# A change to a kernel

A Trainium2 kernel in raw Bass. Each change is traced through the code before it is run; then its result is given, and at the end why.

## The inputs

From the reference program:

~~~python
kernel_name = 'mk_perceiver_d2_seqx_r4_c846f5'
~~~

The reference program's inputs, by name, type and shape:

~~~text
x: float32 [4, 256, 256]
ctx_1024: float32 [4, 4096, 256]
L0_xattn_w_q: float32 [256, 256]
L0_xattn_b_q: float32 [256]
L0_xattn_w_k: float32 [256, 256]
L0_xattn_b_k: float32 [256]
L0_xattn_w_v: float32 [256, 256]
L0_xattn_b_v: float32 [256]
L0_xattn_w_o: float32 [256, 256]
L0_xattn_b_o: float32 [256]
L0_attn_Wqkv_w: float32 [768, 256]
L0_attn_Wqkv_b: float32 [768]
L0_attn_conv_w: float32 [256, 256, 3]
L0_attn_conv_b: float32 [256]
L0_attn_out_w: float32 [256, 256]
L0_attn_out_b: float32 [256]
L0_ffn_Wqkv: float32 [6, 256, 3072]
L0_ffn_q_scale: float32 [6, 64]
L0_ffn_k_scale: float32 [6, 64]
L0_ffn_Wo: float32 [6, 1024, 256]
L0_ffn_ln_g: float32 [6, 256]
L0_ffn_ln_b: float32 [6, 256]
L0_ffn_W1: float32 [6, 256, 1364]
L0_ffn_b1: float32 [6, 1364]
L0_ffn_W2: float32 [6, 682, 256]
L0_ffn_b2: float32 [6, 256]
L1_xattn_Wq: float32 [256, 256]
L1_xattn_Wk: float32 [256, 256]
L1_xattn_Wv: float32 [256, 256]
L1_xattn_Wo: float32 [256, 256]
L1_xattn_bo: float32 [256]
L1_attn_conv_w: float32 [256, 4]
L1_attn_Wq: float32 [256, 128]
L1_attn_Wkg: float32 [256, 128]
L1_attn_Wv: float32 [256, 256]
L1_attn_Wg: float32 [256, 256]
L1_attn_bg: float32 [256]
L1_attn_Wout: float32 [256, 256]
L1_attn_aug_balance: float32 [128]
L1_ffn_gate_w: float32 [64, 256]
L1_ffn_gate_bias: float32 [64]
L1_ffn_w_gate: float32 [64, 256, 128]
L1_ffn_w_up: float32 [64, 256, 128]
L1_ffn_w_down: float32 [64, 128, 256]
~~~

## The kernel

This version passes the check below. Parts that the changes do not touch are left out, as marked.

~~~python
from contextlib import ExitStack
import numpy as np
import concourse.bass as bass
from concourse import mybir
F32 = mybir.dt.float32
BF16 = mybir.dt.bfloat16
F32R = mybir.dt.float32r
ALU = mybir.AluOpType
ACT = mybir.ActivationFunctionType
AX = mybir.AxisListType
P = 128
B, S, D = 4, 256, 256
# ... lines 13 to 16 left out
SK = 4096
# ... lines 18 to 21 left out
        self.sem, self.step, self.base, self.n = sem, step, 0, 0
# ... lines 23 to 25 left out
class Waits:
    def __init__(self, engine):
        self.engine, self.passed = engine, {}
    def wait_ge(self, flow, n):
        value = flow.base + n * flow.step
        if n > 0 and self.passed.get(flow.sem.name, 0) < value:
            self.engine.wait_ge(flow.sem, value)
            self.passed[flow.sem.name] = value
class Core:
    def __init__(self, nc, ctx):
        self.nc, self.ctx, self.flows = nc, ctx, {}
    def flow(self, name, step=1):
# ... lines 38 to 42 left out
    def begin(self):
        for f in self.flows.values():
# ... lines 45 to 65 left out
def even(*jobs):
# ... lines 67 to 69 left out
    for tick in range(ticks):
        for n, (job, steps, late) in enumerate(jobs):
# ... lines 72 to 80 left out
def round_robin(*jobs):
    jobs = list(jobs)
    while jobs:
        for job in list(jobs):
# ... lines 85 to 87 left out
            else:
                yield got
# ... lines 90 to 129 left out
        self.var_ready, self.half = c.flow("var_ready"), c.flow("half")
# ... lines 131 to 158 left out
class Cross(Stage):
# ... lines 160 to 168 left out
    KT = KB // P
# ... lines 170 to 177 left out
    def __init__(self, c, name, ctx_t, wq, wk, wv, wo, bq, bk, bv, bo, kscratch, load=None):
        super().__init__(c)
        nc = c.nc
        self.ins = dict(ctx_t=ctx_t, wq=wq, wk=wk, wv=wv, wo=wo, bq=bq, bk=bk, bv=bv, bo=bo)
        self.kscratch, self.load = kscratch, load
        KB, KT, VW, NKB, CH = self.KB, self.KT, self.VW, self.NKB, self.CH
        with ExitStack() as ctx:
# ... lines 185 to 190 left out
            self.wq_sb, self.wo_sb = sb("wq", [P, KC, D]), sb("wo", [P, KC, D])
# ... lines 192 to 237 left out
        self.plan = self.steps()
        self.count_uses()
    def keys(self, i, mt):
        return [("key", i, mt, j) for j in range(self.KB // self.PC)]
    def filling(self):
        values = lambda i: [("value", i, t) for t in range(self.KT // 2)]
        out = self.keys(0, 1) + values(0)
        for i in range(1, self.ITEMS):
            out += self.keys(i, 0) + self.keys(i, 1) + values(i)
        return out
    def steps(self):
        out = [("weights",), ("ctx", 0), ("ctx", 1), ("split", 0), ("ones",), ("norm",)]
        keys = self.keys(0, 0)
        out += keys[0:1] + [("turn",), ("query", 0, 0), ("query", 0, 1), ("stack_q", 0), ("split", 1)]
        out += keys[1:2] + [("stack_k", 0), ("ctx", 2), ("ctx", 3), ("late",)]
# ... lines 253 to 255 left out
        for t in range(-self.LEAD, total + 20, 2):
# ... lines 257 to 259 left out
            if at == 0 and 0 <= quad + 1 < 4 * self.ITEMS:
                side.append(("max_rows", quad + 1))
            if at == 4 and 1 <= quad <= 4 * self.ITEMS:
                side.append(("gather", quad - 1))
            if t < 0 or at % 4 == 0:
                job = next(jobs, None)
                if job is not None:
                    side.append(job)
                    if job[0] == "value" and job[2] % 2 == 1:
                        m = 2 * (job[1] + 1) + job[2] // 2
                        if m < 2 * self.ITEMS:
                            side.append(("split", m))
                        if m + 2 < 2 * self.ITEMS:
                            side.append(("ctx", m + 2))
            b, at_b = divmod(t - 10, 12)
            if 0 <= b < B - 1 and at_b in (0, 4):
                side.append(("query", b + 1, at_b // 4))
            if 0 <= b < B - 1 and at_b == 8:
                side.append(("stack_q", b + 1))
            b, at_b = divmod(t - batch, batch)
            if 0 <= b < B:
                if at_b == 14:
                    side.append(("turn_out", b))
                if at_b == 18:
                    side.append(("project_out", b))
# ... lines 285 to 287 left out
            if second and top % 8 == 6:
                out.append(("place_max", top // 8))
            for n in (t - 2, t - 1):
                if 0 <= n < total:
                    out.append(("weigh", n))
            unit, at_u = divmod(t + 30, 16)
            if at_u == 0 and 1 <= unit < 2 * self.ITEMS:
                out.append(("stack_k", unit))
            if quad >= 2 and at == 2:
                b, kb = divmod((quad - 2) // 4, self.NKB)
                if kb == self.NKB - 1 and b < B:
                    out.append(("combine", b, (quad - 2) % 4))
        return out
    def count_uses(self):
        self.use, self.bank_of, self.away, self.before = {}, [], [], []
# ... lines 303 to 306 left out
        for step in self.plan:
# ... lines 308 to 313 left out
            if kind in ("key", "query"):
                self.chunk[step] = len(self.chunk)
            if kind not in ("key", "value", "query", "max", "gather", "max_rows", "turn_out", "project_out"):
                continue
            self.use[step] = len(self.away)
            engine = "dve" if kind in ("max", "project_out") else "act"
            for _ in range(2 if kind == "max" else 1):
# ... lines 321 to 323 left out
                else:
                    at = side % 4 if not done[0] else 2 + (kind not in ("key", "value"))
# ... lines 326 to 328 left out
                count[engine] += 1
                self.bank_of.append(bank)
                self.away.append((self.dve_out if engine == "dve" else self.act_out, count[engine]))
                self.before.append(last.get(at))
# ... lines 333 to 335 left out
    def split_of(self, step):
        n, width = self.chunk[step], self.PC if step[0] == "key" else S
# ... lines 338 to 343 left out
    def sp(self, sp):
        x, on, c = self, Waits(sp), self.c
        ins = x.ins
        for step in x.plan:
            kind, *a = step
            if kind == "weights":
                for j, w in enumerate(("wk", "wv")):
# ... lines 351 to 360 left out
            elif kind == "late":
# ... lines 362 to 366 left out
                sp.dma_start(x.wo_sb[:, :, :],
                             ins["wo"].rearrange("(k p) n -> p k n", p=P)).then_inc(*x.late_in.one())
# ... lines 369 to 382 left out
            elif kind == "key" or kind == "query":
                n = x.chunk[step]
                on.wait_ge(x.k_parts, 2 * n + 2)
                if kind == "key":
# ... lines 387 to 393 left out
            elif kind == "stack_q":
# ... lines 395 to 397 left out
                for mt in range(2):
                    for j, part in enumerate(x.QUERY_PART):
# ... lines 400 to 406 left out
            elif kind == "stack_k":
# ... lines 408 to 413 left out
                for j in range(x.KB // x.PC):
                    x.staged(on, ("key", unit // 2, unit % 2, j))
                for j, part in enumerate(x.KEY_PART):
# ... lines 417 to 434 left out
    def pool(self, pool):
# ... lines 436 to 441 left out
        for step in x.plan:
            kind, *a = step
            if kind == "split":
# ... lines 445 to 454 left out
            elif kind == "key" or kind == "query":
# ... lines 456 to 481 left out
    def act(self, act):
        x, on = self, Waits(act)
        DH = x.DH
        for step in x.plan:
# ... lines 486 to 492 left out
            elif kind == "split":
# ... lines 494 to 497 left out
            elif kind == "turn":
                turn_act(act, on, x.xt, x.banks, x.turned, x.xt_act)
            elif kind == "key" or kind == "query":
# ... lines 501 to 504 left out
                src = bank[:, 0:x.PC if kind == "key" else S]
                if kind == "key" and x.ins["bk"] is not None:
# ... lines 507 to 569 left out
    def dve(self, dve):
        x, on, c = self, Waits(dve), self.c
        DH, VW, NKB = x.DH, x.VW, x.NKB
        for step in x.plan:
# ... lines 574 to 582 left out
            elif kind == "norm":
# ... lines 584 to 586 left out
            elif kind == "split":
# ... lines 588 to 595 left out
            elif kind == "turn":
# ... lines 597 to 677 left out
    def pe(self, pe):
        x, on, c = self, Waits(pe), self.c
        KT, NKB = x.KT, x.NKB
        for step in x.plan:
# ... lines 682 to 692 left out
            if kind == "turn":
# ... lines 694 to 705 left out
            elif kind == "key":
# ... lines 707 to 809 left out
class Attention:
    LAG = 3
    def __init__(self, c, name, ctx, banks, n_pt, at_once, rounds, skip):
# ... lines 813 to 815 left out
        self.keys, self.first, self.off = (P, 2 * P - skip), (0, skip), (0, P)
        self.width, self.n_pt, self.step = sum(self.keys), n_pt, P // at_once
# ... lines 818 to 828 left out
    def steps(self, n0, heads):
        full = []
        for i in range(len(heads) + self.LAG + 1):
            out = []
            if i < len(heads):
                out.append(("front", n0 + i, *heads[i]))
            if 0 <= i - 1 < len(heads):
                out.append(("divide", n0 + i - 1, *heads[i - 1]))
            if 0 <= i - self.LAG < len(heads):
                if len(full) == self.at_once + 1:
                    out.append(("apply", full[0][0], full[0][1], tuple(h for _, _, h in full[:-1])))
                    full = full[-1:]
                n = n0 + i - self.LAG
                full.append((n, *heads[i - self.LAG]))
                out.append(("turn", n, *heads[i - self.LAG]))
            if i == len(heads) + self.LAG:
                out.append(("apply", full[0][0], full[0][1], tuple(h for _, _, h in full)))
            yield out
    def pe_step(self, pe, on, st, step):
        kind, n, b, h = step
        NS = len(self.s_banks)
        if kind == "front":
# ... lines 851 to 853 left out
            for q in range(2):
                mm = pe.matmul(s[:, self.off[q]:self.off[q] + self.keys[q]], st.q_of(b, h, q),
                               st.k_of(b, h, self.first[q], self.keys[q]), start=False, stop=(q == 1))
            mm.then_inc(*self.s_full.one())
        elif kind == "turn":
# ... lines 859 to 868 left out
        elif kind == "apply":
# ... lines 870 to 874 left out
            for first, cols, keys, kt in ((True, slice(0, 2 * P), slice(0, 2 * P), 0),
                                          (False, slice(P, 2 * P), slice(2 * P, 3 * P), 1)):
                for j, head in enumerate(heads):
                    mm = pe.matmul(self.o_bank[self.step * j:self.step * j + self.step, cols],
                                   st.v_of(b, kt, head), self.pt[:, (n + j) % self.n_pt, keys],
# ... lines 880 to 882 left out
    def dve_step(self, dve, on, st, step):
        kind, n, b, h = step
        t3 = self.stat[:, n % 5, :, :]
        if kind == "front":
# ... lines 887 to 890 left out
            for q in range(2):
                dve.tensor_reduce(t3[:, 0, q:q + 1], s[:, self.off[q]:self.off[q] + self.keys[q]], AX.X,
# ... lines 893 to 900 left out
        elif kind == "divide":
# ... lines 902 to 906 left out
    def pool_step(self, pool, on, st, step):
        kind, n, b, h = step
        if kind == "divide":
# ... lines 910 to 913 left out
    def act_step(self, act, on, st, step):
        kind, n, b, h = step
        t3 = self.stat[:, n % 5, :, :]
        if kind == "front":
# ... lines 918 to 920 left out
            for q in range(2):
                at = slice(self.off[q], self.off[q] + self.keys[q])
# ... lines 923 to 925 left out
        elif kind == "turn":
# ... lines 927 to 931 left out
        elif kind == "apply":
# ... lines 933 to 936 left out
class Conv(Stage):
# ... lines 938 to 942 left out
    def __init__(self, c, g):
# ... lines 944 to 946 left out
        with ExitStack() as ctx:
            def sb(n, shape, dt=F32):
                return ctx.enter_context(nc.sbuf_tensor(f"ca_{n}", shape, dt))
            self.wq, self.wk, self.wo = (sb(n, [P, KC, D]) for n in ("wq", "wk", "wo"))
# ... lines 951 to 974 left out
    def projections(self):
# ... lines 976 to 981 left out
        for n, (kind, a) in enumerate(out):
            dve += 4 if kind == "q" else 1
            act += 4 if kind == "q" else 0
            yield kind, a, n, (n + 4) % 8, dve, act
# ... lines 986 to 998 left out
    def sp(self, sp):
        g = self.g
        for dst, src in ((self.wq, "ca_wq"), (self.wk, "ca_wk"), (self.wv, "ca_wv"), (self.wo, "ca_wo")):
# ... lines 1002 to 1009 left out
    def pool(self, pool):
        on = Waits(pool)
        for i, b in enumerate((0, S + 1)):
# ... lines 1013 to 1034 left out
        for kind, a, n, bank, _, _ in self.projections():
# ... lines 1036 to 1042 left out
        for step in self.steps[0]:
# ... lines 1044 to 1051 left out
        for step in self.steps[1]:
# ... lines 1053 to 1062 left out
        for kind, a, n, bank, _, _ in self.projections():
# ... lines 1064 to 1077 left out
        for step in self.steps[0]:
# ... lines 1079 to 1086 left out
        for step in self.steps[1]:
# ... lines 1088 to 1097 left out
    def pe(self, pe):
# ... lines 1099 to 1102 left out
        for kind, a, n, bank, _, _ in uses:
# ... lines 1104 to 1123 left out
        for step in self.steps[0]:
# ... lines 1125 to 1136 left out
                                   self.cc[:, kk, b, t:t + S], start=(i == 0), stop=(i == 3 * self.G - 1))
                mm.then_inc(*self.cv_full.one())
        on.wait_ge(self.cv_dve, 4 * self.G * B)
        on.wait_ge(self.cv_act, 4 * self.G * B)
        for step in self.steps[1]:
            self.at.pe_step(pe, on, self, step)
        on.wait_ge(self.at.o_out, 2 * self.G * B)
        for t in range(NT):
            b, qt = divmod(t, 2)
            on.wait_ge(self.x_chain, 4 * (t - 2) + 1)
            for kk in range(self.G):
                mm = pe.matmul(self.banks[6 + t % 2][:, 0:D], self.cc[:, kk, b, 1 + qt * P:1 + (qt + 1) * P],
                               self.wo[:, kk, :], start=(kk == 0), stop=(kk == self.G - 1))
            mm.then_inc(*self.out_full.one())
def conv_attention(c, g):
    c.run(Conv(c, g))
    c.begin()
DEPTH = 6
WINDOW = 64
LH = 64
INNER = H * LH
FF = int(D * 4 * 2 / 3)
FC = -(-FF // P)
FFP = FC * P
# ... lines 1161 to 1167 stand in the diff
        self.p = ctx.enter_context(nc.sbuf_tensor(f"{name}_p", [P, 2 * self.NP, self.WIDTH], F32))
        self.pt = ctx.enter_context(nc.sbuf_tensor(f"{name}_pt", [P, 4, 3 * P], F32))
        self.stat = ctx.enter_context(nc.sbuf_tensor(f"{name}_stat", [P, self.NP, 4, 2, 2], F32))
        f = c.flow
        self.s_full, self.max_done, self.exp_done = f("at_s_full"), f("at_max_done"), f("at_exp_done")
        self.div_dve, self.div_pool = f("at_div_dve"), f("at_div_pool")
        self.t_full, self.t_out = f("at_t_full"), f("at_t_out")
        self.pv_done, self.o_out = f("at_pv_done"), f("at_o_out")
    def scores(self, n):
        return self.s_banks[n % 3]
    def pe_front(self, pe, on, st, p):
        for odd in range(2):
            on.wait_ge(self.exp_done, 2 * (2 * p + odd - 3) + 2)
            pe.matmul(self.scores(2 * p + odd)[:, 0:2 * self.BLOCK], self.c.ident_bf[:, :], st.mask[:, :],
                      start=True, stop=False)
        j, hp = divmod(p, H // 2)
        for q in range(2):
            for odd in range(2):
                rows = slice(64 * odd, 64 * odd + 64)
                at = slice(self.BLOCK * q, self.BLOCK * q + self.KEYS[q])
                mm = pe.matmul(self.scores(2 * p + odd)[:, at], st.q[rows, j % 2, hp, q * P:(q + 1) * P],
                               st.kt[rows, j % 2, hp, self.FIRST[q]:self.FIRST[q] + self.KEYS[q]],
                               start=False, stop=(q == 1))
                if q == 1:
                    mm.then_inc(*self.s_full.one())
    def dve_front(self, dve, on, st, p):
        t = self.stat[:, p % self.NP, :, :, :]
        on.wait_ge(self.div_dve, 2 * (p - self.NP) + 2)
        on.wait_ge(self.div_pool, p - self.NP + 1)
# ... lines 1197 to 1205 left out
    def act_front(self, act, on, st, p):
        t = self.stat[:, p % self.NP, :, :, :]
        on.wait_ge(self.max_done, 3 * p + 3)
        on.wait_ge(self.t_full, 2 * (p - self.NP) + 2)
        for odd in range(2):
            n = 2 * p + odd
            for q in range(2):
                act.activation(self.p[:, n % (2 * self.NP), P * q:P * q + self.KEYS[q]],
# ... lines 1214 to 1216 left out
    def weights(self, p, q):
        lo = 2 * (p % self.NP)
        return (self.p[:, lo:lo + 2, P * q:P * q + self.KEYS[q]],
                self.stat[:, p % self.NP, 3, :, q:q + 1].to_broadcast([P, 2, self.KEYS[q]]))
    def dve_divide(self, dve, on, p):
        t = self.stat[:, p % self.NP, :, :, :]
# ... lines 1223 to 1230 left out
        pool.tensor_tensor(w, w, rec, ALU.mult).then_inc(*self.div_pool.one())
    def pe_turn(self, pe, on, n):
        on.wait_ge(self.div_dve, 2 * (n // 2) + 2)
        on.wait_ge(self.div_pool, n // 2 + 1)
        on.wait_ge(self.t_out, n)
        src = self.p[:, n % (2 * self.NP), :]
        pe.transpose(self.t_bank[:, 0:P], src[:, 0:P], self.c.ident[:, :])
        pe.matmul(self.t_bank[WINDOW:P, P:2 * P], src[:, P:P + WINDOW], self.c.ident[:, :],
                  start=True, stop=True)
        pe.transpose(self.t_bank[:, 2 * P:3 * P], src[:, P + WINDOW:self.WIDTH],
                     self.c.ident[:, :]).then_inc(*self.t_full.one())
    def act_turn(self, act, on, n):
        on.wait_ge(self.t_full, n + 1)
        on.wait_ge(self.pv_done, (n - 4) // 2 + 1)
        act.activation(self.pt[:, n % 4, :], self.t_bank[:, 0:3 * P], ACT.Copy).then_inc(*self.t_out.one())
    def pe_apply(self, pe, on, st, p):
        on.wait_ge(self.t_out, 2 * p + 2)
        on.wait_ge(self.o_out, p)
        hp = p % (H // 2)
        for kt, cols, keys in ((0, slice(0, 2 * P), slice(0, 2 * P)), (1, slice(P, 2 * P), slice(2 * P, 3 * P))):
            for odd in range(2):
                mm = pe.matmul(self.o_bank[64 * odd:64 * odd + 64, cols],
                               st.v[:, kt, (2 * hp + odd) * LH:(2 * hp + odd + 1) * LH],
                               self.pt[:, (2 * p + odd) % 4, keys], start=(kt == 0), stop=(kt == 1))
# ... lines 1255 to 1260 stand in the diff
        super().__init__(c)
        nc, self.g, HP = c.nc, g, self.HP
        with ExitStack() as ctx:
            def sb(n, shape, dt=F32):
                return ctx.enter_context(nc.sbuf_tensor(f"lt_{n}", shape, dt))
            self.wqk, self.wval = sb("wqk", [P, 2, KC, 2 * INNER], F32R), sb("wval", [P, 2, KC, INNER], F32R)
            self.raw = sb("raw", [P, 2, KC, self.CW])
            self.wo, self.w1, self.w2 = sb("wo", [P, HP, D]), sb("w1", [P, KC, 2 * FFP]), sb("w2", [P, FC, D])
            self.scl, self.rot = sb("scl", [P, 2, 4, LH]), sb("rot", [P, 4, 2, LH])
            self.tab = sb("tab", [P, 2, 4, 2, LH])
            self.b2 = sb("b2", [P, 2, D])
            self.ffc, self.lnc = sb("ffc", [P, DEPTH, 2, FC]), sb("lnc", [P, DEPTH, 2, KC])
            self.mask = sb("mask", [P, 2 * Band.BLOCK], BF16)
            self.xs, self.xt = sb("xs", [P, 2, 2, P]), sb("xt", [P, 2, 2, KC, S], F32R)
            self.r_qk = sb("r_qk", [P, 2, INNER])
            self.t_sq, self.t_rot = sb("t_sq", [P, 2, 512]), sb("t_rot", [P, 2, 512])
            self.nrm, self.rq = sb("nrm", [P, 2, 3, H]), sb("rq", [P, 2, H, 2])
            self.q, self.kt = sb("q", [P, 2, HP, S]), sb("kt", [P, 2, HP, S])
            self.v = sb("v", [P, 2, INNER])
            self.ot = sb("ot", [P, HP, S])
            self.fs, self.ft = sb("fs", [P, 2, D]), sb("ft", [P, KC, S])
            self.fst, self.fmv, self.frs = sb("fst", [P, 2, 6]), sb("fmv", [P, 2, 2]), sb("frs", [P, 2, 2])
            self.gl, self.u = sb("gl", [P, 2, S]), sb("u", [P, FC, S])
            self.banks = [ctx.enter_context(nc.psum_tensor(f"lt_bank{i}", [P, 512], F32)) for i in range(8)]
            self.at = Band(c, "lt", ctx, self.banks[0:3], self.banks[4], self.banks[3])
        f, d = c.flow, c.dma_flow
        self.park_out, self.park_in, self.small_in = d("lt_park_out"), d("lt_park_in"), d("lt_small_in")
        self.mask_in, self.mask_ready = d("mask_in"), f("mask_ready")
        self.wq_in = [d("lt_wq_in0"), d("lt_wq_in1")]
        self.wb_in = [d(f"lt_w{n}_in") for n in ("o", "1", "2")]
        self.raw_in, self.w_high, self.w_low = [d("lt_raw_in0"), d("lt_raw_in1")], f("w_high"), f("w_low")
        self.x_high = f("lt_x_high")
        self.xs_in, self.fs_in = [d("lt_xs_in0"), d("lt_xs_in1")], d("lt_fs_in")
        self.zeros, self.bank_zero = f("lt_zeros"), f("lt_bank_zero")
        self.normed, self.tab_done = f("normed"), f("lt_tab_done")
        self.gen_full, self.gen_free = f("lt_gen_full"), [f(f"lt_gen_free{i}") for i in range(3)]
        self.rot_done, self.rot_add, self.sum_done = f("lt_rot_done"), f("lt_rot_add"), f("lt_sum_done")
        self.sum_max, self.rnorm, self.rq_done = f("lt_sum_max"), f("lt_rnorm"), f("lt_rq_done")
        self.k_scaled, self.fs_zero, self.f_chain = f("lt_k_scaled"), f("lt_fs_zero"), f("chain")
        self.f_var, self.f_rstd, self.f_scaled = f("lt_f_var"), f("lt_f_rstd"), f("lt_f_scaled")
        self.gelu_done, self.fin = f("lt_gelu_done"), f("lt_fin")
        self.x_chain, self.var_ready = f("x_chain"), f("var_ready")
# ... lines 1303 to 1310 stand in the diff
        put = self.plan.append
        put(("load_front", 0))
        put(("raw", 0))
        put(("raw", 1))
        for b in range(2):
            put(("shift", 0, b))
        put(("load_mask",))
        put(("tables", 0))
        for n in range(self.CHUNKS):
            put(("split", n))
            if n + 2 < self.CHUNKS:
                put(("raw", n + 2))
        for n in range(3):
            put(("load_back", 0, n))
        put(("features", 0, 0))
        put(("shift", 0, 2))
        jobs = [(l, b) for l in range(DEPTH) for b in range(B)]
        for n in range(len(jobs) + 2):
            parts = [(part(*jobs[n - lag]), steps, late) for lag, (part, steps, late) in
                     enumerate(((self.front, 20, 0), (self.back, 39, 0), (self.gated, 17, 0.1)))
                     if 0 <= n - lag < len(jobs)]
            even(*parts)
    def front(self, l, b):
        put = self.plan.append
        if b == 2 and l + 1 < DEPTH:
            put(("load_front", l + 1))
        if b == 3 and l + 1 < DEPTH:
            put(("tables", l + 1))
        first, more = self.CHUNKS * (l + 1), b == B - 1 and l + 1 < DEPTH
        if more:
            put(("raw", first))
            put(("raw", first + 1))
        yield ()
# ... lines 1344 to 1352 stand in the diff
                yield ()
        def weights(n):
            if more:
                for i in (n, n + 1):
                    put(("split", first + i))
                    put(("raw", first + i + 2))
# ... lines 1359 to 1371 stand in the diff
            put(("features", l2, b2))
            if l2 == 0 and b2 + 2 < B:
                put(("shift", 0, b2 + 2))
        yield from turn(1, 1)
    def back(self, l, b):
        put, j = self.plan.append, self.job(l, b)
        p0 = self.HP * j
        put(("attend", p0))
        yield ()
        for tile in range(2):
# ... lines 1382 to 1402 stand in the diff
        if b == B - 1 and l + 1 < DEPTH:
            put(("load_back", l + 1, 0))
    def gated(self, l, b):
        put = self.plan.append
        put(("fs", l, b))
        yield ()
        yield ()
        yield ()
        put(("f_stats", l, b))
        yield ()
        yield ()
        put(("f_scale", l, b))
        yield ()
        put(("ft", l, b))
        yield ()
        for mc in range(0, FC, 2):
            put(("w1", l, b, mc))
            put(("w1", l, b, mc + 1))
            put(("gate", l, b, mc))
            yield ()
        if b == B - 1 and l + 1 < DEPTH:
            put(("load_back", l + 1, 1))
        for tile in range(2):
            put(("w2", l, b, tile))
            yield ()
        if b == B - 1 and l + 1 < DEPTH:
            put(("load_back", l + 1, 2))
        if l + 1 < DEPTH:
            put(("shift", l + 1, b))
    def scale_of(self, p):
        j, hp = divmod(p, self.HP)
        return self.rq[:, j % 2, 2 * hp:2 * hp + 2, :]
    def chunk(self, n):
        l, i = divmod(n, self.CHUNKS)
        src = self.g("lt_wqkv")[l].rearrange("(k p) n -> p k n", p=P)[:, :, i * self.CW:(i + 1) * self.CW]
        if i < 4:
            return src, self.wqk[:, :, :, i * self.CW:(i + 1) * self.CW], ("proj", l - 1, B - 1, 1, i // 2, i % 2)
        i -= 4
        return src, self.wval[:, :, :, i * self.CW:(i + 1) * self.CW], ("values", l - 1, B - 1, 1, i)
# ... lines 1442 to 1451 left out
    def sp(self, sp):
# ... lines 1453 to 1458 left out
        for dst, src in ((self.ffc, "lt_ffc"), (self.lnc, "lt_lnc")):
            sp.dma_start(dst[:, :, :, :], g(src).rearrange("p (a b c) -> p a b c", a=DEPTH,
                                                           b=2)).then_inc(*self.small_in.one())
        for step in self.plan:
# ... lines 1463 to 1475 left out
            elif kind == "load_back":
                l, n = a
                dst, src = ((self.wo, "lt_wo"), (self.w1, "lt_w1"), (self.w2, "lt_w2"))[n]
                last = (("wo", l - 1, B - 1, 1), ("w1", l - 1, B - 1, FC - 1), ("w2", l - 1, B - 1, 1))[n]
# ... lines 1480 to 1484 left out
                sp.dma_start(self.at.p[:, 0, :], g("band")).then_inc(*self.mask_in.one())
            elif kind == "shift":
                l, b = a
                j = self.job(l, b)
                self.y_wait(on, l, b)
                on.wait_ge(self.zeros, 1)
                if j >= 2:
                    on.wait_ge(self.gen_full, self.use["features", *divmod(j - 2, B)] + 1)
                xs = self.xs[:, j % 2, :, :]
                sp.dma_start(xs[1:P, :, :], y[0:P - 1, 2 * b:2 * b + 2, P:D]).then_inc(*self.xs_in[j % 2].one())
                sp.dma_start(xs[0:1, 1, :], y[P - 1:P, 2 * b, P:D]).then_inc(*self.xs_in[j % 2].one())
            elif kind == "fs":
                l, b = a
                j = self.job(l, b)
                for tile in range(2):
                    on.wait_ge(*self.freed(("wo", l, b, tile)))
                if j:
                    on.wait_ge(self.gen_full, self.use["ft", *divmod(j - 1, B)] + 1)
                fs = self.fs
                sp.dma_start(fs[:, :, 0:P], y[:, 2 * b:2 * b + 2, 0:P]).then_inc(*self.fs_in.one())
                sp.dma_start(fs[1:P, :, P:D], y[0:P - 1, 2 * b:2 * b + 2, P:D]).then_inc(*self.fs_in.one())
                sp.dma_start(fs[0:1, 1, P:D], y[P - 1:P, 2 * b, P:D]).then_inc(*self.fs_in.one())
        on.wait_ge(self.gen_full, self.use["wo", DEPTH - 1, B - 1, 1] + 1)
        sp.dma_start(self.ot[:, :, :], c.parked).then_inc(*self.park_in.one())
# ... lines 1509 to 1515 stand in the diff
                pn = 4 * self.job(l, b) + 2 * tile + sec
                t = (2 * pn + half) % 2
                on.wait_ge(self.rot_done, 3 * (2 * pn + half) + 3)
                out = self.r_qk[:, pn % 2, half * 512:(half + 1) * 512]
                pool.tensor_tensor(out, out, self.t_rot[:, t, :], ALU.add).then_inc(*self.rot_add.one())
            elif kind == "norm":
                l, b, tile, sec = a
                j = self.job(l, b)
                pn = 4 * j + 2 * tile + sec
                n = self.nrm[:, pn % 2, :, :]
                on.wait_ge(self.sum_max, pn + 1)
                pool.tensor_tensor(n[:, 2, :], n[:, 1, :], c.minus_half[:, 0:H],
                                   ALU.pow).then_inc(*self.rnorm.one())
                if sec == 0:
                    on.wait_ge(self.rnorm, pn + 1)
                    on.wait_ge(self.at.exp_done, 2 * H * (j - 1))
                    pool.tensor_scalar(self.rq[:, j % 2, :, tile], n[:, 2, :], 8.0, None,
                                       ALU.mult).then_inc(*self.rq_done.one())
            elif kind == "divide":
                self.at.pool_divide(pool, on, a[0])
            elif kind == "f_stats":
                j = self.job(*a)
                on.wait_ge(self.f_var, j + 1)
                pool.tensor_tensor(self.frs[:, 1, :], self.frs[:, 0, :], c.minus_half[:, 0:2],
                                   ALU.pow).then_inc(*self.f_rstd.one())
# ... lines 1541 to 1547 stand in the diff
                j, bank = self.job(l, b), self.bank(step)
                par, free = j % 2, self.freed(step)[0]
            if kind == "features":
                on.wait_ge(self.gen_full, self.use[step] + 1)
                act.activation(self.xt[:, par, 0, :, :], bank[:, :].rearrange("p (k s) -> p k s", k=KC),
                               ACT.Copy).then_inc(*self.x_high.one())
            elif kind == "split":
                n, = a
                _, parts, last = self.chunk(n)
                on.wait_ge(self.raw_in[n % 2], n // 2 + 1)
                if n >= self.CHUNKS:
                    on.wait_ge(self.gen_full, self.use[last] + 1)
                act.activation(parts[:, 0, :, :], self.raw[:, n % 2, :, :],
                               ACT.Copy).then_inc(*self.w_high.one())
            elif kind == "proj":
                tile, sec, half = a[2:]
                tn = 2 * (4 * j + 2 * tile + sec) + half
                on.wait_ge(self.rot_done, 3 * tn + 3)
                on.wait_ge(self.sum_done, tn - 1)
                act.activation(self.t_sq[:, tn % 2, :].rearrange("p (h d) -> p h d", d=LH),
                               bank[:, :].rearrange("p (h d) -> p h d", d=LH),
                               ACT.Square).then_inc(*free.one())
            elif kind == "turn":
                tile, sec, half = a[2:]
                src = bank[:, :].rearrange("p (j t) -> p j t", j=4)
# ... lines 1573 to 1575 left out
                out = self.kt if sec else self.q
                act.activation(out[:, par, hs, ts], src, ACT.Copy).then_inc(*free.one())
            elif kind == "values":
                tile, half = a[2:]
                on.wait_ge(self.gen_full, self.use[step] + 1)
                on.wait_ge(self.at.pv_done, self.HP * j)
                act.activation(self.v[:, tile, half * 512:(half + 1) * 512], bank[:, :],
                               ACT.Copy).then_inc(*free.one())
            elif kind == "attend":
                self.at.act_front(act, on, self, a[0])
            elif kind == "set_keys":
                self.at.act_turn(act, on, a[0])
            elif kind == "apply":
                p, = a
                j, hp = divmod(p, self.HP)
                on.wait_ge(self.at.pv_done, p + 1)
                if j:
                    on.wait_ge(self.gen_full, self.use["wo", *divmod(j - 1, B), 1] + 1)
                act.activation(self.ot[:, hp, :], self.at.o_bank[:, 0:S], ACT.Copy).then_inc(*self.at.o_out.one())
            elif kind == "gate":
                l, b, mc = a
                on.wait_ge(self.small_in, 3)
                on.wait_ge(self.gen_full, self.use["w1", l, b, mc + 1] + 1)
                for m in (mc, mc + 1):
                    n = FC * self.job(l, b) + m
                    if n >= 2:
                        lb, mo = divmod(n - 2, FC)
                        on.wait_ge(*self.freed(("w1", *divmod(lb, B), mo)))
                    act.activation(self.gl[:, n % 2, :], self.bank(("w1", l, b, m))[:, S:2 * S], ACT.Gelu,
                                   bias=self.ffc[:, l, 1, m:m + 1]).then_inc(*self.gelu_done.one())
    def dve(self, dve):
# ... lines 1607 to 1613 stand in the diff
                for q in range(2):
                    at, keys = self.at.BLOCK * q, self.at.KEYS[q]
                    dve.tensor_copy(self.mask[:, at:at + keys],
                                    self.at.p[:, 0, P * q:P * q + keys]).then_inc(*self.mask_ready.one())
                dve.memset(self.mask[:, P:self.at.BLOCK], NEG).then_inc(*self.mask_ready.one())
                dve.memset(self.at.t_bank[:, :], 0.0).then_inc(*self.bank_zero.one())
            elif kind == "split":
                n, = a
                _, parts, _ = self.chunk(n)
                on.wait_ge(self.w_high, n + 1)
                dve.tensor_tensor(parts[:, 1, :, :], self.raw[:, n % 2, :, :], parts[:, 0, :, :].bitcast(F32),
                                  ALU.subtract).then_inc(*self.w_low.one())
            elif kind == "features":
                l, b = a
                j = self.job(l, b)
                on.wait_ge(self.x_high, j + 1)
                dve.tensor_tensor(self.xt[:, j % 2, 1, :, :],
                                  self.bank(step)[:, :].rearrange("p (k s) -> p k s", k=KC),
                                  self.xt[:, j % 2, 0, :, :].bitcast(F32),
                                  ALU.subtract).then_inc(*self.freed(step)[0].one())
            elif kind == "tables":
                l, = a
                i = l % 2
                on.wait_ge(self.wq_in[i], 2 * (l // 2 + 1))
# ... lines 1638 to 1642 left out
            elif kind == "proj":
                l, b, tile, sec, half = a
                pn, bank = 4 * self.job(l, b) + 2 * tile + sec, self.bank(step)
# ... lines 1646 to 1649 left out
                def table(j, lo, hi):
                    return (self.tab[:, l % 2, 2 * sec + j, tile:tile + 1, lo:hi]
# ... lines 1652 to 1654 left out
                if pn >= 2:
                    jo, ts = divmod(pn - 2, 4)
                    on.wait_ge(self.gen_full, self.use["turn", *divmod(jo, B), *divmod(ts, 2), 1] + 1)
# ... lines 1658 to 1663 left out
            elif kind == "sumsq":
                l, b, tile, sec, half = a
                pn = 4 * self.job(l, b) + 2 * tile + sec
                on.wait_ge(*self.freed(("proj", *a)))
                if sec == 0:
# ... lines 1669 to 1674 left out
            elif kind == "norm":
                l, b, tile, sec = a
                pn = 4 * self.job(l, b) + 2 * tile + sec
# ... lines 1678 to 1680 left out
            elif kind == "scale_k":
# ... lines 1682 to 1688 left out
            elif kind == "attend":
                on.wait_ge(self.rq_done, 2 * (a[0] // self.HP) + 2)
                self.at.dve_front(dve, on, self, a[0])
            elif kind == "divide":
                self.at.dve_divide(dve, on, a[0])
            elif kind == "wo":
# ... lines 1695 to 1699 left out
            elif kind == "fs":
                j = self.job(*a)
                if j:
                    on.wait_ge(self.gen_full, self.use["ft", *divmod(j - 1, B)] + 1)
                dve.memset(self.fs[0:1, 0, P:D], 0.0).then_inc(*self.fs_zero.one())
            elif kind == "f_stats":
# ... lines 1706 to 1708 left out
                for q in range(2):
                    dve.bn_stats(self.fst[:, q, :], self.fs[:, q, :]).then_inc(*self.f_chain.one())
# ... lines 1711 to 1715 left out
            elif kind == "f_scale":
                on.wait_ge(self.f_rstd, self.job(*a) + 1)
                for q in range(2):
                    dve.tensor_scalar(self.fs[:, q, :], self.fs[:, q, :], self.fmv[:, q, 0:1],
                                      self.frs[:, 1, q:q + 1], ALU.subtract,
                                      ALU.mult).then_inc(*self.f_scaled.one())
            elif kind == "ft":
# ... lines 1723 to 1726 left out
                if j:
                    on.wait_ge(self.gen_full, self.use["w1", *divmod(j - 1, B), FC - 1] + 1)
                for k in range(KC):
                    fx = dve.tensor_scalar(self.ft[:, k, :], self.bank(step)[:, k * S:(k + 1) * S],
# ... lines 1731 to 1733 left out
            elif kind == "gate":
                l, b, mc = a
                j = self.job(l, b)
                if j:
                    on.wait_ge(self.gen_full, self.use["w2", *divmod(j - 1, B), 1] + 1)
                for m in (mc, mc + 1):
                    n, at = FC * j + m, ("w1", l, b, m)
# ... lines 1741 to 1744 left out
            elif kind == "w2":
# ... lines 1746 to 1754 left out
        for t in range(NT):
            on.wait_ge(self.fin, 2 * self.job(DEPTH - 1, t // 2) + 2)
# ... lines 1757 to 1760 left out
    def pe(self, pe):
# ... lines 1762 to 1764 left out
        for step in self.plan:
# ... lines 1766 to 1771 left out
            if kind == "features":
# ... lines 1773 to 1780 left out
            elif kind == "proj":
                tile, sec, half = a[2:]
                col = sec * INNER + half * 512
                on.wait_ge(*self.freed(("features", l, b)))
                on.wait_ge(self.w_low, self.CHUNKS * l + 2 * sec + half + 1)
# ... lines 1786 to 1793 left out
            elif kind == "turn":
                tile, sec, half = a[2:]
                pn = 4 * j + 2 * tile + sec
                if sec == 0:
# ... lines 1798 to 1805 left out
            elif kind == "values":
                tile, half = a[2:]
                on.wait_ge(*self.freed(("features", l, b)))
                on.wait_ge(self.w_low, self.CHUNKS * l + 4 + half + 1)
# ... lines 1810 to 1817 left out
            elif kind == "attend":
                p, = a
                j, hp = divmod(p, self.HP)
                if hp == 0:
                    l, b = divmod(j, B)
                    for tile in range(2):
                        for sec in range(2):
                            for half in range(2):
                                on.wait_ge(*self.freed(("turn", l, b, tile, sec, half)))
                self.at.pe_front(pe, on, self, p)
            elif kind == "set_keys":
                self.at.pe_turn(pe, on, a[0])
            elif kind == "apply":
                p, = a
                j, hp = divmod(p, self.HP)
                if hp == 0:
                    for tile in range(2):
                        for half in range(2):
                            on.wait_ge(*self.freed(("values", *divmod(j, B), tile, half)))
                self.at.pe_apply(pe, on, self, p)
            elif kind == "wo":
                tile, = a[2:]
                on.wait_ge(self.at.o_out, self.HP * (j + 1))
                on.wait_ge(self.wb_in[0], l + 1)
                for k in range(self.HP):
                    mm = pe.matmul(bank[:, 0:D], self.ot[:, k, tile * P:(tile + 1) * P], self.wo[:, k, :],
                                   start=(k == 0), stop=(k == self.HP - 1))
                mm.then_inc(*self.gen_full.one())
            elif kind == "ft":
                on.wait_ge(self.f_scaled, 2 * j + 2)
                for k in range(KC):
                    for q in range(2):
                        tr = pe.transpose(bank[:, (2 * k + q) * P:(2 * k + q + 1) * P],
                                          self.fs[:, q, k * P:(k + 1) * P], c.ident[:, :])
                tr.then_inc(*self.gen_full.one())
            elif kind == "w1":
                m, = a[2:]
                on.wait_ge(*self.freed(("ft", l, b)))
                on.wait_ge(self.wb_in[1], l + 1)
                for gate in (1, 0):
                    for k in range(KC):
                        mm = pe.matmul(bank[:, gate * S:(gate + 1) * S],
                                       self.w1[:, k, gate * FFP + m * P:gate * FFP + (m + 1) * P],
                                       self.ft[:, k, :], start=(k == 0), stop=(k == KC - 1))
                mm.then_inc(*self.gen_full.one())
            elif kind == "w2":
                tile, = a[2:]
                for m in range(FC):
                    on.wait_ge(*self.freed(("w1", l, b, m)))
                on.wait_ge(self.wb_in[2], l + 1)
                for k in range(FC):
                    mm = pe.matmul(bank[:, 0:D], self.u[:, k, tile * P:(tile + 1) * P], self.w2[:, k, :],
# ... lines 1870 to 2103 left out
class Experts(Stage):
# ... lines 2105 to 2107 left out
    def __init__(self, c, g):
# ... lines 2109 to 2143 left out
        self.plan = even((choice, self.CHOICE, 0), (first, self.AHEAD, 0))
        for u in range(self.AHEAD, units):
            self.plan += [("up", u), ("down", u - self.AHEAD)]
        self.plan += [("down", u) for u in range(units - self.AHEAD, units)]
    def sp(self, sp):
# ... lines 2149 to 2153 left out
        for e in range(EXPERTS):
# ... lines 2155 to 2157 left out
            for j, src in enumerate(("moe_wg", "moe_wu")):
# ... lines 2159 to 2161 left out
    def pool(self, pool):
        on = Waits(pool)
        for k, flow in enumerate((self.xt_dve, self.xt_act)):
# ... lines 2165 to 2171 left out
        for kind, n in self.plan:
# ... lines 2173 to 2199 left out
    def act(self, act):
        on = Waits(act)
        turn_act(act, on, self.xt, self.banks, self.turned, self.xt_act)
        for half in range(2):
            for k, flow in enumerate((self.xt_dve, self.xt_act)):
# ... lines 2205 to 2212 left out
        for kind, u in self.plan:
# ... lines 2214 to 2224 left out
    def dve(self, dve):
# ... lines 2226 to 2234 left out
        for kind, n in self.plan:
# ... lines 2236 to 2319 left out
    def pe(self, pe):
# ... lines 2321 to 2331 left out
        for kind, n in self.plan:
# ... lines 2333 to 2357 left out
            elif kind == "down":
# ... lines 2359 to 2362 left out
                for p in range(2):
                    on.wait_ge(self.y_out, 2 * (n - 2) + p + 1)
                    for j in range(2):
                        q = 2 * p + j
                        for m, (hpart, wpart) in enumerate(PARTS):
# ... lines 2368 to 2374 left out
def scratch_tensors(nc):
    return {"keys": nc.dram_tensor("keys", (2 * B * (SK // 1024) + 2, 2, P, 1024), F32, kind="Internal").ap(),
            "parked": nc.dram_tensor("parked", (P, NT, D), F32, kind="Internal").ap()}
# ... lines 2378 to 2387 left out
def more_layout(a, o, rows, cols):
# ... lines 2389 to 2395 left out
    for bias in (b[0:D], a["L0_attn_conv_b"]):
        for which in range(2):
            column = np.zeros((P, KC), bias.dtype)
            column[second == which] = cols(bias[order])[second == which]
            columns.append(column)
# ... lines 2401 to 2410 left out
    w1 = np.zeros((DEPTH, D, 2, FFP), f)
    w1[..., :FF] = a["L0_ffn_W1"].reshape(DEPTH, D, 2, FF)
    o["lt_w1"] = w1.reshape(DEPTH, D, 2 * FFP)
    w2 = np.zeros((DEPTH, FFP, D), f)
    w2[:, :FF] = a["L0_ffn_W2"]
    o["lt_w2"] = w2
    b1 = np.zeros((DEPTH, 2, FFP), f)
    b1[..., :FF] = a["L0_ffn_b1"].reshape(DEPTH, 2, FF)
# ... lines 2419 to 2421 left out
    o["lt_b2"] = np.ascontiguousarray(np.broadcast_to(a["L0_ffn_b2"][:, None], (DEPTH, P, D)))
    qs, ks = a["L0_ffn_q_scale"], a["L0_ffn_k_scale"]
    scl = np.stack([qs, np.roll(qs, 32, 1), ks, np.roll(ks, 32, 1)], 1).reshape(DEPTH, 1, 4 * LH)
    o["lt_scl"] = np.ascontiguousarray(np.broadcast_to(scl, (DEPTH, P, 4 * LH)))
    half = np.arange(0, LH, 2, dtype=f)
# ... lines 2427 to 2448 left out
    o["moe_wg"], o["moe_wu"], o["moe_wd"] = (a[f"L1_ffn_w_{n}"] for n in ("gate", "up", "down"))
    o["upper"] = np.triu(np.ones((P, P), np.float32))
def build(nc, ins, out, scratch, first=0, last=5):
    with ExitStack() as ctx:
# ... lines 2453 to 2455 left out
        c.parked = scratch["parked"]
# ... lines 2457 to 2464 left out
        for i in range(first, last + 1):
            STAGES[i](c, ins.get, scratch, load)
        c.run(Store(c, out))
STAGES = [
    lambda c, g, d, load: cross_attention(c, "xa0", g("ctx_t"), g("xa0_wq"), g("xa0_wk"), g("xa0_wv"),
                                          g("xa0_wo"),
                                    g("xa0_bq"), g("xa0_bk"), g("xa0_bv"), g("xa0_bo"), d["keys"],
# ... lines 2472 to 2474 left out
    lambda c, g, d, load: cross_attention(c, "xa1", g("ctx_t"), g("xa1_wq"), g("xa1_wk"), g("xa1_wv"), g("xa1_wo"),
                                    None, None, None, g("xa1_bo"), d["keys"]),
# ... lines 2477 to 2508 left out
~~~

## The check

Each version is built for the chip and then run in the instruction-level simulator with its race detector on. The run must end, and the outputs must be finite and agree with the reference within bounds. A version can fail by a data race, a semaphore race, a deadlock, NaN or inf, wrong values, a read of memory that it has not written, or a refusal by the build. The simulator fills memory that was never written with NaN and refuses most reads of bytes that still belong to an earlier tile. The race detector takes semaphore waits and drains, with what follows from them, as order. Queue order serves between TensorE's matmuls and transposes, except in the row-tile case below; on another engine it does not order a compute instruction's write after an earlier compute instruction's read, whatever the distance. It also counts as data races, when nothing orders them, two engines on one PSUM bank and 32-partition quadrant, reads included; two matmuls from different row tiles of one tiling mode into one bank and quadrant; and two Pool instructions in which different Q7 cores both read or both write the same 16 partitions, the cores being counted from each operand's start partition. A wait on an engine's compute instruction covers its earlier compute instructions. Most reads of SBUF or PSUM bytes last written under another tensor's name are refused, padding included.

## Change 1, to the kernel above

~~~diff
--- before.py
+++ after.py
@@ -1161,7 +1161,7 @@
 class Band:
     KEYS, FIRST, BLOCK = (P, 2 * P - WINDOW), (0, WINDOW), 2 * P - WINDOW
     WIDTH = P + BLOCK
-    NP = 3
+    NP = 2
     def __init__(self, c, name, ctx, s_banks, t_bank, o_bank):
         nc = c.nc
         self.c, self.s_banks, self.t_bank, self.o_bank = c, s_banks, t_bank, o_bank
@@ -1255,6 +1255,13 @@
         mm.then_inc(*self.pv_done.one())
 class Local(Stage):
     HP = H // 2
+    PE_TIME = dict(features=0.5, proj=1.5, values=1.5, turn=0.5, attend=1.0, set_keys=0.6, apply=0.6, wo=3.4,
+                   ft=0.5, w1=1.7, w2=2.6)
+    LATER = dict(act=dict(attend=1.6, proj=1.9, gate=0.1),
+                 dve=dict(attend=0.1, proj=0.1, sumsq=2.7, norm=3.5, scale_k=7.0, divide=4.6, gate=1.2, split=1.2,
+                          features=0.7, f_scale=1.0),
+                 pool=dict(proj=1.7, norm=3.8, divide=5.2, f_stats=0.7))
+    RANK = ("proj", "sumsq", "norm", "attend", "f_stats", "scale_k", "divide", "f_scale")
     CW = 512
     CHUNKS = 6
     def __init__(self, c, g):
@@ -1303,8 +1310,46 @@
         self.plan = []
         self.order()
         kinds = ("features", "proj", "turn", "values", "wo", "ft", "w1", "w2")
-        banked = [s for s in self.plan if s[0] in kinds]
-        self.use = {s: n for n, s in enumerate(banked)}
+        self.banked = [s for s in self.plan if s[0] in kinds]
+        self.use = {s: n for n, s in enumerate(self.banked)}
+        self.orders = {engine: self.order_of(engine) for engine in ("act", "dve", "pool")}
+    def order_of(self, engine):
+        begins, ends, now = {}, {}, 0.0
+        for step in self.plan:
+            begins[step] = now
+            now += self.PE_TIME.get(step[0], 0.0)
+            ends[step] = now
+        keys = {}
+        for step in self.plan:
+            key = ends[step] + self.LATER[engine].get(step[0], 0.0)
+            rank = self.RANK.index(step[0]) if step[0] in self.RANK else len(self.RANK)
+            for need in self.needed_by(step):
+                if need in begins:
+                    key = min(key, begins[need] - 0.01 * (len(self.RANK) + 1 - rank))
+            keys[step] = key
+        return sorted(self.plan, key=lambda step: keys[step])
+    def needed_by(self, step):
+        kind, *a = step
+        out = []
+        if step in self.use:
+            out += [self.banked[n] for n in (self.use[step] + 3,) if n < len(self.banked)]
+        if kind == "gate":
+            l, b, mc = a
+            out += [self.banked[n] for n in (self.use["w1", l, b, mc] + 3,) if n < len(self.banked)]
+            out.append(("w2", l, b, 0))
+        elif kind == "proj" or kind == "sumsq":
+            out.append(("turn", *a[0:4], 0))
+        elif kind == "norm":
+            out.append(("turn", *a, 0))
+        elif kind == "scale_k":
+            out.append(("turn", *a, 1, 0))
+        elif kind == "divide":
+            out.append(("set_keys", 2 * a[0]))
+        elif kind == "attend":
+            out += [("attend", a[0] + 1), ("set_keys", 2 * a[0])]
+        elif kind == "f_stats" or kind == "f_scale":
+            out.append(("ft", *a))
+        return out
     def job(self, l, b):
         return B * l + b
     def order(self):
@@ -1344,9 +1389,13 @@
         def project(tile, sec):
             for half in range(2):
                 put(("proj", l, b, tile, sec, half))
-                yield ()
                 put(("sumsq", l, b, tile, sec, half))
+                if half == 0:
+                    yield ()
             put(("norm", l, b, tile, sec))
+            if sec:
+                put(("scale_k", l, b, tile))
+            yield ()
         def turn(tile, sec):
             for half in range(2):
                 put(("turn", l, b, tile, sec, half))
@@ -1359,13 +1408,11 @@
         yield from project(0, 0)
         yield from project(0, 1)
         yield from turn(0, 0)
-        put(("scale_k", l, b, 0))
         yield from round_robin(project(1, 0), turn(0, 1))
         yield from project(1, 1)
         weights(0)
         yield from turn(1, 0)
         weights(2)
-        put(("scale_k", l, b, 1))
         yield ()
         if (l, b) != (DEPTH - 1, B - 1):
             l2, b2 = divmod(self.job(l, b) + 1, B)
@@ -1382,21 +1429,19 @@
             for half in range(2):
                 put(("values", l, b, tile, half))
                 yield ()
-        for i in range(1, self.HP + 2):
-            p = p0 + i
-            if i <= self.HP:
-                put(("divide", p - 1))
-            if i < self.HP:
+        put(("divide", p0))
+        for p in range(p0 + 1, p0 + self.HP + 1):
+            if p < p0 + self.HP:
                 put(("attend", p))
+                put(("divide", p))
             yield ()
-            if i >= 2:
-                for n in (2 * p - 4, 2 * p - 3):
-                    put(("set_keys", n))
-                    yield ()
-                put(("apply", p - 2))
+            for n in (2 * p - 2, 2 * p - 1):
+                put(("set_keys", n))
                 yield ()
-            if b == B - 1 and l + 1 < DEPTH and i in (2, 3):
-                put(("split", self.CHUNKS * (l + 1) + 2 + i))
+            if b == B - 1 and l + 1 < DEPTH and p - p0 in (2, 3):
+                put(("split", self.CHUNKS * (l + 1) + 2 + p - p0))
+            put(("apply", p - 1))
+            yield ()
         for tile in range(2):
             put(("wo", l, b, tile))
             yield ()
@@ -1509,7 +1554,7 @@
     def pool(self, pool):
         c, on = self.c, Waits(pool)
         pool.memset(self.xs[0:1, :, 0, :], 0.0).then_inc(*self.zeros.one())
-        for step in self.plan:
+        for step in self.orders["pool"]:
             kind, *a = step
             if kind == "proj":
                 l, b, tile, sec, half = a
@@ -1541,7 +1586,7 @@
         stats_rstd(c, pool, on, self.var_ready)
     def act(self, act):
         on = Waits(act)
-        for step in self.plan:
+        for step in self.orders["act"]:
             kind, *a = step
             if kind in ("features", "proj", "turn", "values"):
                 l, b = a[0:2]
@@ -1607,7 +1652,7 @@
         c, on, y = self.c, Waits(dve), self.c.x
         on.wait_ge(self.park_out, B)
         normalise(c, dve, y, self.normed)
-        for step in self.plan:
+        for step in self.orders["dve"]:
             kind, *a = step
             if kind == "load_mask":
                 on.wait_ge(self.mask_in, 1)
~~~

### Trace

1. Diff, in order.
 - `NP = 3` becomes 2. It touches `p` (2·NP slots), `stat`, the `p % NP` indices and the waits using `p - self.NP`.
 - New tables `PE_TIME`, `LATER`, `RANK`.
 - `banked`, `orders`, `order_of`, `needed_by`: a sorted step list per engine.
 - `project`: `sumsq` follows `proj` directly, and `scale_k` follows the sec-1 `norm`. Touches `r_qk`, `t_sq`, `nrm`.
 - The two old `put(("scale_k", ...))` lines go.
 - `back`: `divide` follows its `attend`, and turns run one pair behind instead of two. `split` moves before `apply`.
 - pool, act and dve iterate `self.orders[...]`. PE and SP keep `self.plan`.

2. NP = 2: is a slot of `p` or `stat` reused early? `p` has 4 head slots, so pair p takes those of pair p-2. `act_front` waits `t_full` ≥ 2(p-2)+2 = 2p-2, which means both transposes of pair p-2 are done. `dve_front` waits `div_dve` ≥ 2p-2 and `div_pool` ≥ p-1, so the `stat` readers of pair p-2 are done. For p=2: `t_full` 2, `div_dve` 2, `div_pool` 1. The waits scale with NP, and SBUF use shrinks. `load_mask` still borrows `p[:, 0, :]`, which exists. Storage is sound.

3. Does the PE order of `back` hang with two slots? INNER is two halves of 512, so H = 16 and HP = 8. PE runs attend p0, values, attend p0+1, set_keys 2p0, 2p0+1, apply p0, attend p0+2, and so on. The last trip, p = p0+8, skips attend and turns pair p0+7. Act's exp of pair p needs the turns of pair p-2, which precede `attend p` on PE. `pe_front` for p needs `exp_done` up to head 2p-2, the first head of pair p-1. That exp needs only turns of pair p-3. `act_turn` with `(n - 4) // 2 + 1` needs apply of the pair two back, already issued. No cycle here. Pairs: attend 8, divide 8, set_keys 16, apply 8 per job.

4. Pacing: new `back` yields 1+4+8·4+2 = 39, equal to the 39 given to `even`. The old loop gave 1+4+9+24+2 = 40, so `even` already coped with a count unlike its number (`gated` has 12 against 17). The interior of `even` is left out.

5. Can the sorts deadlock? Test: give each PE step the value `ends`, and each other step its key. If every producer's value is at most its consumer's, with ties in plan order, no cycle exists.
 - PE to consumer: keys start at `ends` plus a non-negative amount. The use+3 cap is at least `ends` + 1.0 (two PE steps of ≥ 0.5) less 0.09, so it stays above.
 - Consumer to PE bank reuse: key is below `begins` of use+3 where capped. For `gate` the cap is use(mc)+3, covering both banks, and it is ≥ `ends` of w1 mc+1 plus 0.5 less 0.01.
 - `attend`: caps at attend p+1 and set_keys 2p, both less 0.06. `divide` is capped at set_keys 2p less 0.03, so it does not precede its exp. dve 0.1 ≤ act 1.6, and dve divide 4.6 ≤ pool 5.2.

6. Projection chain. dve proj e+0.1, pool proj e+1.7, act proj e+1.9, sumsq e+2.7, dve norm e+3.5, pool norm e+3.8, scale_k e+7.0. Turn caps subtract 0.09, 0.08, 0.07, 0.04 in that sequence, so order survives capping. Act proj tn waits `sum_done` ≥ tn-1, meaning sumsq tn-2, at most e(tn-2)+2.7. Its own key is at least e(tn-2)+3.0-0.09 = +2.91. This margin holds. `t_rot`'s two slots: pool proj tn-2 at +1.7 against dve proj tn at ≥ +3.1.

7. Are counters still indexed in order within each kind? `e`, use+3 begins and turn begins all grow with tn, and `sorted` is stable, so `rot_done`, `rot_add`, `sum_done`, `sum_max` and `rnorm` keep their sequence. `attend` keys grow too, since the cap at attend p+1 lies under the next key. Shared `gen_free` semaphores get increments from act and dve, yet use n+3 can be freed only after PE wrote it, and PE first waits for use n's release. No wait can be met by the wrong increment.

8. `nrm[:, pn % 2]` and `r_qk`: can scale_k of pn=1 now run after work of pn=3? It is capped before turn(0,1,0), while project(1,1) starts after round_robin has finished turn(0,1). dve proj waits `gen_full` for the turn of pn-2, and that turn consumed the scaled keys. For `nrm` slot 0, norm(pn) at e+3.5 precedes sumsq(pn+1, 0) at ≥ e+4.2. Its turn cap does not bite first, as a later project or turns intervene. So the `sum_done` that the act proj of pn+2 waits on still covers norm(pn). The explicit `nrm` waits are in left-out lines.

9. Splits: act key is now, dve now+1.2, SP loads raw n+2 after the dve split n (that wait is left out). At the start all dve splits have key 1.2 and features 0.5+0.7 = 1.2, tied and in plan order. PE's first proj waits for features while dve proj has key 2.1, hence nothing blocks it. At a layer change, act split f+2 may have a key of now+1.0, just under dve split f at now+1.2. A hang would need an earlier dve step waiting on a later act step. The nearest, sumsq of project(1,1), waits on act's proj, whose key is at most e+1.9 and sorts before act split f+2. Chunks 4 and 5 are still emitted at p-p0 = 2, 3, after `values` of that job.

10. `gate`: `gl` slot n%2 needs dve's gate two m back. That is key ≤ ends+1.2 against the next act gate at ≥ ends+3.4. FC = 6, so pairs are even. Bank order between act and dve stays with `gelu_done`. `f_stats` pool e+0.7, cap -0.05; `f_scale` +1.0, cap -0.02; both precede ft.

11. PSUM sharing on reordering: act proj waits `rot_done` 3·tn+3 before reading the bank dve read. Score banks are guarded by `max_done` then `exp_done`, `t_bank` by `t_out`, and `o_bank` by `o_out`. These are semaphore guards, not queue order. The Trainium skill's PSUM page asks for exactly that, by bank and quadrant.

12. Weighing: no certain fault was found. The riskiest accesses are `nrm` and `t_sq` reuse under the new dve order, closed by `on.wait_ge(self.sum_done, tn - 1)` with the sort margin of step 6. Next is pair-slot reuse, closed by `on.wait_ge(self.t_full, 2 * (p - self.NP) + 2)`. The residual risk is a same-engine write-after-read in a left-out line that leaned on plan order, or a tight hang. The forecast is that the version passes.

Verdict before the run: it passes the check (chance of passing: 83 in 100).

### Result

The version deadlocked.

~~~text
DeadlockException: Deadlock detected!
simulate(): machine quiescent with 15 timeline(s) still parked — deadlock:
  Core 0: DVE waits for SP, SP waits for DVE.
  Core 0: DVE is stuck at I-29470 (EventSemaphore, just before kernel.py:1755): lt_fs_in (Sem185) is 1104 and must be >= 1152. SP I-19646 (DMACopy, kernel.py:1549) would add 16, but comes 1 instruction after I-19645, where SP is stuck; 2 more instructions would add to it.
  Core 0: SP is stuck at I-19645 (EventSemaphore, just before kernel.py:1549): lt_gen_free2 (Sem192) is 252 and must be >= 253. DVE I-29483 (TensorTensor, kernel.py:1743) would add 1, but comes 8 instructions after I-29470, where DVE is stuck; 3 more instructions would add to it.
  Core 0: ACT is stuck at I-24533 (EventSemaphore, just before kernel.py:1649): lt_gen_full (Sem189) is 759 and must be >= 762. PE I-38851 (Matmult, kernel.p
~~~

## Trying a fix

The message, whose ACT line is cut, has DVE waiting for `lt_fs_in` 1152 at 1104. At 48 per job, that is `f_stats` of job 23. SP's `fs` waits for `lt_gen_free2` 253; likely this is `wo` tile 1, whose DVE add comes 8 instructions after the stuck one. `gen_full` 759 shows that PE finished that `wo`. In the last round only `gated` remains, so no PE step separates `wo` from `ft`: `ends[wo]` equals `begins[ft]`, here T. The new `f_stats` cap gives T-0.05, while DVE's `wo` and its `fs` memset keep T. The dve sort therefore reverses them. A repair must cap both below `f_stats`. Lifting the `f_stats` cap instead would change the order kept towards `ft`; ranking `wo` and `fs` first keeps all existing offsets.

~~~diff
--- before.py
+++ after.py
@@ -1262,5 +1262,5 @@
                           features=0.7, f_scale=1.0),
                  pool=dict(proj=1.7, norm=3.8, divide=5.2, f_stats=0.7))
-    RANK = ("proj", "sumsq", "norm", "attend", "f_stats", "scale_k", "divide", "f_scale")
+    RANK = ("wo", "fs", "proj", "sumsq", "norm", "attend", "f_stats", "scale_k", "divide", "f_scale")
     CW = 512
     CHUNKS = 6
@@ -1348,6 +1348,6 @@
         elif kind == "attend":
             out += [("attend", a[0] + 1), ("set_keys", 2 * a[0])]
-        elif kind == "f_stats" or kind == "f_scale":
-            out.append(("ft", *a))
+        elif kind in ("wo", "fs", "f_stats", "f_scale"):
+            out.append(("ft", *a[0:2]))
         return out
     def job(self, l, b):
~~~

In the last job the DVE keys become T-0.11 for `wo` tile 1, T-0.10 for `fs`, T-0.05 for `f_stats` and T-0.02 for `f_scale`, so SP can load `fs`. Older ranks keep their offsets, because length and index both grow by two. `wo` now sorts slightly before its PE end, but nothing PE needs for that `wo` lies in the gap. The remaining risk is a race in reordered or left-out lines that the deadlock hid. Chance of passing: 77 in 100.

The patched version passed the check.

The run confirms that putting `wo` and `fs` below `f_stats` removes the deadlock, and the race detector found nothing behind it; the patched version was not run on a chip. The patch cures the fault. That `wo` tile 1 is the awaited release rests partly on left-out lines, and that it is the last PE step before the last `ft` rests on the left-out interior of `even`. DVE's sort and pair reuse are kept, and no wait is added. A floor in `order_of` at the producers' keys would be another place, so "must cap both" was too strict.

## Why change 1 failed

Two in-order queues must not each wait for a later instruction of the other; this follows from the code and the message. Before the change DVE walked `self.plan`, where `wo`, `fs` and `f_stats` stand in that order. A chip would hang as well (not run); the Trainium skill's page on debugging hangs lists unsatisfiable semaphore waits as a cause.

The trace in hindsight. Step 5 went wrong. It required "every producer's value is at most its consumer's" but tested chosen pairs only, and never the path DVE `wo` to SP `fs` to DVE `f_stats`. SP was left out of the test although step 1 noted that it keeps `self.plan`. Step 10 checked `f_stats` only towards its consumer, "both precede ft", and not towards its producers.

The printed code showed it: `PE_TIME` gives `fs`, `f_stats` and `f_scale` no time, and `gated` of the last job runs alone in `order`.

Steps 5 and 10 also overlooked the cap from `out.append(("w2", l, b, 0))`. In the last job it puts the key of `gate` 4 at 0.01 below `ends` of `w1` 5, so "stays above" and "≥ ends+3.4" are not exact, though this is not the fault reported and the patched version passes with it. Step 12's "no certain fault was found" rested on the gap in step 5.

To carry over. When a change sorts each engine's steps by computed keys capped before their consumers, compute the keys along every producer chain, including those through a queue left in plan order. Do so for the last job, where zero-time steps have no other work between them.
